# A change to a kernel

A Trainium2 kernel in raw Bass. Each change is traced through the code before it is run; then its result is given, and at the end why.

## The inputs

The reference program's inputs, by name, type and shape:

~~~text
L0_attn_x: float32 [4, 1024, 128]
L0_attn_wq: float32 [1, 128, 128]
L0_attn_wk: float32 [1, 128, 128]
L0_attn_wv: float32 [1, 128, 128]
L0_attn_wo: float32 [1, 128, 128]
L0_ffn_gate_weight: float32 [8, 128]
L0_ffn_W1: float32 [8, 128, 512]
L0_ffn_b1: float32 [8, 512]
L0_ffn_W2: float32 [8, 512, 128]
L0_ffn_b2: float32 [8, 128]
L0_ffn_Ws1: float32 [128, 512]
L0_ffn_bs1: float32 [512]
L0_ffn_Ws2: float32 [512, 128]
L0_ffn_bs2: float32 [128]
~~~

## The kernel

This version passes the check below. Parts that the changes do not touch are left out, as marked.

~~~python
from contextlib import ExitStack
import concourse.bass as bass
from concourse import mybir
ALU = mybir.AluOpType
ACT = mybir.ActivationFunctionType
AX = mybir.AxisListType
F32 = mybir.dt.float32
F32R = mybir.dt.float32r
BF16 = mybir.dt.bfloat16
I32 = mybir.dt.int32
P = 128
EPS = 1e-5
# ... lines 13 to 17 left out
RSQRT_MAGIC = 0x5F3759DF
def moe_layer(nc, x_in, wq_in, wk_in, wv_in, wo_in, gate_in, W1_in, b1_in, W2_in, b2_in,
              Ws1_in, bs1_in, Ws2_in, bs2_in, cos_in, sin_in, out):
    B, T, D = x_in.shape
    E, _, F = W1_in.shape
    assert D == P and F % P == 0 and T % 512 == 0
    TB = T // P
    NT = B * TB
    S = B * T
    NF = F // P
    K_TOP = 2 * S
    CH = 512
    NC = S // CH
    NE = E + 1
# ... lines 32 to 39 stand in the diff
    with ExitStack() as ctx:
        def sb(name, shape, dt):
            return ctx.enter_context(nc.sbuf_tensor(name, shape, dt))
        def pb(name, shape, dt):
            return ctx.enter_context(nc.psum_tensor(name, shape, dt))
        def sem(name):
            return ctx.enter_context(nc.semaphore(name))
        ident = sb("ident", [P, P], F32)
        ident_b = sb("ident_b", [P, P], BF16)
        mask_b = sb("mask_b", [P, P], BF16)
        before_b = sb("before_b", [P, P], BF16)
        ones_b = sb("ones_b", [P, P], BF16)
        pick_b = sb("pick_b", [P, E, P], BF16)
        costab = sb("costab", [P, T], F32)
        sintab = sb("sintab", [P, T], F32)
        w4 = sb("w4", [P, 4, D], F32)
        wvo = sb("wvo", [P, 3, D], F32)
        wp = sb("wp", [P, D], F32)
        rows = sb("rows", [NROWS, P], F32)
        cols = sb("cols", [P, NROWS], F32)
        gw_hi = sb("gw_hi", [P, P], F32R)
# ... lines 61 to 80 stand in the diff
        ra = sb("ra", [P, E, NT], F32)
        rb = sb("rb", [P, E, NT], F32)
        pow2 = sb("pow2", [P, E, NT], I32)
        rs = sb("rs", [P, 2, NT], F32)
        bit = sb("bit", [P, 32], I32)
        found = sb("found", [P, 1], I32)
        cand = sb("cand", [P, 1], I32)
        flag = sb("flag", [P, 1], I32)
        count_b = sb("count_b", [P, 1], BF16)
        count_f = sb("count_f", [P, 2], F32)
        eq_b = sb("eq_b", [P, E * NT], BF16)
        zeros = sb("zeros", [P, E * NT], F32)
        g_parts = sb("g_parts", [P, NT, 3, E], BF16)
        gT = sb("gT", [P, S], BF16)
        lgT = sb("lgT", [P, T], F32)
        w_raw = sb("w_raw", [P, 2, 2 * F], F32)
        w_hi = sb("w_hi", [P, 2, 2 * F], F32R)
        w_lo = sb("w_lo", [P, 2, 2 * F], F32R)
        h = [prob[:].rearrange("p a (f c) -> p (a f) c", c=CH), probT[:].rearrange("p a (f t) c -> p (a f) (t c)", f=2)]
        h_hi = sb("h_hi", [P, 2, NF, CH], F32R)
# ... lines 101 to 108 stand in the diff
        hbank = [big[f // 2][:, (f % 2) * 512:(f % 2) * 512 + 512] for f in range(NF)]
        s_w = sem("attention_weights_loaded")
        s_x = sem("x_loaded")
# ... lines 112 to 120 stand in the diff
        s_max = sem("row_max_ready")
        s_prob = sem("probs_ready")
        s_turn = sem("probs_turned")
        s_probT = sem("turned_probs_copied")
        s_att = sem("attention_tile_summed")
        s_x2 = sem("attention_added")
        s_hi2 = sem("normed2_hi_ready")
        s_lo2 = sem("normed2_lo_ready")
        s_lg = sem("logits_copied")
        s_lgT = sem("logits_turned")
        s_lgc = sem("logits_by_token_ready")
        s_gw = sem("gate_weight_ready")
# ... lines 133 to 143 left out
        s_gated = sem("expert_step_gated")
        s_acc = sem("expert_step_added")
        s_cnt = sem("count_ready")
        s_tot = sem("count_summed")
        s_gp = sem("gate_parts_ready")
        s_gt = sem("gate_parts_turned")
        s_gTc = sem("gate_parts_copied")
        s_fin = sem("result_turned")
        s_res = sem("result_added")
        s_out = sem("result_stored")
        s_dve = sem("vector_chain")
        s_pool0 = sem("pool_chain")
# ... lines 156 to 168 stand in the diff
            def w1_of(e):
                return W1_in[bass.ds(e, 1), :, :].rearrange("a d f -> d (a f)")
            def w2_of(e):
                return W2_in[bass.ds(e, 1), :, :].rearrange("a (c p) d -> p (a c) d", p=P)
            load_expert(0, Ws1_in, Ws2_in.rearrange("(c p) d -> p c d", p=P))
            sp.wait_ge(s_raw, 32)
            load_expert(1, w1_of(0), w2_of(0))
            with nc.sync.Fori(0, E // 2 - 1) as ep:
                for par in range(2):
                    sp.wait_ge(s_wlo, ep * 2 + (par + 2))
                    load_expert(par, w1_of(ep * 2 + (par + 1)), w2_of(ep * 2 + (par + 1)))
            sp.wait_ge(s_wlo, E)
            load_expert(0, w1_of(E - 1), w2_of(E - 1))
            for b in range(B):
                sp.wait_ge(s_res, b + 1)
                sp.dma_start(out[b, :, :].rearrange("(t p) d -> p t d", p=P),
                             x2[:, b * TB:(b + 1) * TB, :]).then_inc(s_out, 16)
            sp.wait_ge(s_out, 16 * B)
        @block.gpsimd
        def _(pool):
            g = nc.gpsimd
            n = [0]
            def then(ins):
                n[0] += 1
                ins.then_inc(s_pool0, 1)
                pool.wait_ge(s_pool0, n[0])
            then(g.memset(ident[:], 0.0))
            then(g.affine_select(out=ident[:], in_=ident[:], compare_op=ALU.not_equal, fill=1.0, base=0,
                                 pattern=[[-1, P]], channel_multiplier=1))
            g.tensor_copy(ident_b[:], ident[:]).then_inc(s_const, 1)
            then(g.memset(mask_b[:], 0.0))
            g.affine_select(out=mask_b[:], in_=mask_b[:], compare_op=ALU.is_ge, fill=MASKED, base=0,
                            pattern=[[-1, P]], channel_multiplier=1).then_inc(s_const, 1)
            g.memset(ones_b[:], 1.0).then_inc(s_const, 1)
            then(g.memset(before_b[:], 0.0))
            g.affine_select(out=before_b[:], in_=before_b[:], compare_op=ALU.is_ge, fill=1.0, base=0,
                            pattern=[[-1, P]], channel_multiplier=1).then_inc(s_const, 1)
            then(g.memset(pick_b[:], 0.0))
            for part in range(3):
                then(g.affine_select(out=pick_b[:], in_=pick_b[:], compare_op=ALU.not_equal, fill=1.0,
                                     base=-part * E, pattern=[[-1, E], [0, P]], channel_multiplier=1))
            g.memset(gw_hi[:].bitcast(F32), 0.0).then_inc(s_const, 1)
            g.memset(gw_lo[:].bitcast(F32), 0.0).then_inc(s_const, 1)
# ... lines 212 to 223 stand in the diff
                                ALU.subtract).then_inc(s_wlo, 1)
            def accumulate(done, c, par):
                pool.wait_ge(s_gated, done + 1)
                o = outT[:, bass.ds(c * CH, CH)]
                g.tensor_tensor(o, o, gated[:, par, :], ALU.add).then_inc(s_acc, 1)
            split_weights(0, 1)
            split_weights(1, 2)
            pool.wait_ge(s_acc, 2)
            with nc.gpsimd.Fori(0, NC // 2) as cp:
                for j in range(2):
                    accumulate(cp * 2 + j, cp * 2 + j, j)
            def expert(e, par, split):
# ... lines 236 to 239 left out
                with nc.gpsimd.Fori(1, NC // 2) as cp:
                    for j in range(2):
                        accumulate(e * NC + (cp * 2 + j), cp * 2 + j, j)
            with nc.gpsimd.Fori(0, E // 2 - 1) as ep:
                expert(ep * 2 + 1, 1, True)
                expert(ep * 2 + 2, 0, True)
            expert(E - 1, 1, True)
            expert(E, 0, False)
        @block.scalar
        def _(act):
            a = nc.scalar
            H = D // 2
            for j, w in ((0, wq_in), (2, wk_in)):
                w = w.rearrange("h m d -> m (h d)")
                act.dma_start(w4[:, j, :], w).then_inc(s_w, 16)
                act.dma_start(w4[:, j + 1, 0:H], w[:, H:D]).then_inc(s_w, 16)
                act.dma_start(w4[:, j + 1, H:D], w[:, 0:H]).then_inc(s_w, 16)
# ... lines 257 to 263 left out
            act.dma_start(costab[:], cos_in).then_inc(s_w, 16)
            act.dma_start(sintab[:], sin_in).then_inc(s_w, 16)
            act.wait_ge(s_w, 15 * 16)
            a.mul(w4[:, 0:2, :], w4[:, 0:2, :], QK_SCALE).then_inc(s_act0, 1)
            act.wait_ge(s_pe0, 1)
            a.copy(wvo[:, 1, :], turn[0][:, 0:P]).then_inc(s_act0, 1)
            act.wait_ge(s_pe0, 2)
            a.copy(cols[:], turn[1][:, 0:NROWS]).then_inc(s_act0, 1)
            act.wait_ge(s_act0, 3)
            act.wait_ge(s_const, 6)
            a.copy(gw_hi[:, 0:E], cols[:, ROWS_GW:NROWS]).then_inc(s_act0, 1)
            act.wait_ge(s_pe0, 3)
            a.copy(wp[:], turn[0][:, 0:P]).then_inc(s_act0, 1)
# ... lines 277 to 307 stand in the diff
                for f in range(NF):
                    act.wait_ge(s_h, s * NF + (f + 1))
                    if after:
                        act.wait_ge(s_hilo, s * 2 + (f // 2 - 3))
                    a.activation(h[par][:, f, :], hbank[f], ACT.Gelu_apprx_tanh,
                                 bias=bias[:, f:f + 1]).then_inc(s_gelu, 1)
                if gates:
                    act.wait_ge(s_gbank, s + (1 - NC))
                    act.wait_ge(s_gated, s - 1)
                    a.copy(gate_bc[:, par, :], summ[0][:]).then_inc(s_gbc, 1)
            position(0, 0, cols[:, 0:NF], False, after=False)
            position(1, 1, cols[:, 0:NF], False, after=False)
            with nc.scalar.Fori(1, NC // 2) as cp:
                for j in range(2):
                    position(cp * 2 + j, j, cols[:, 0:NF], False)
            def expert(e, par, split):
                bias = bias_now[:, par, :]
                a.copy(bias, cols[:, bass.ds(e * NF, NF)]).then_inc(s_bias, 1)
                act.wait_ge(s_bias, e)
                position(e * NC, 0, bias, True)
                position(e * NC + 1, 1, bias, True)
# ... lines 329 to 331 left out
                with nc.scalar.Fori(1, NC // 2) as cp:
                    for j in range(2):
                        position(e * NC + (cp * 2 + j), j, bias, True)
            with nc.scalar.Fori(0, E // 2 - 1) as ep:
                expert(ep * 2 + 1, 1, True)
                expert(ep * 2 + 2, 0, True)
            expert(E - 1, 1, True)
            expert(E, 0, False)
        @block.tensor
        def _(pe):
            t = nc.tensor
            pe.wait_ge(s_const, 9)
            pe.wait_ge(s_w, 15 * 16)
            t.transpose(turn[0][:, 0:P], wvo[:, 0, :], ident[:]).then_inc(s_pe0, 1)
            t.transpose(turn[1][:, 0:NROWS], rows[:], ident[0:NROWS, 0:NROWS]).then_inc(s_pe0, 1)
# ... lines 347 to 424 stand in the diff
                return m
            def hidden(c, s, w, f, first=False):
                if not first:
                    pe.wait_ge(s_gelu, s * NF + (f + 1 - NF))
                at = bass.ds(c * CH, CH)
                split_products(hbank[f], w, f * P, (xT_hi[:, at], xT_lo[:, at]), True, True).then_inc(s_h, 1)
            def output(s, w, par, f):
                if f % 2 == 0:
                    pe.wait_ge(s_hilo, s * 2 + (f // 2 + 1))
                m = split_products(turn[par][:], w, F + f * P, (h_hi[:, par, f, :], h_lo[:, par, f, :]),
                                   f == 0, f == NF - 1)
# ... lines 436 to 438 left out
            for f in range(NF):
                hidden(0, 0, 0, f, first=True)
            def count(n):
                pe.wait_ge(s_cnt, n)
                t.matmul(summ[1][:, 0:1], ones_b[:], count_b[:], start=True, stop=True).then_inc(s_tot, 1)
            with nc.tensor.Fori(0, NBIT // 10) as r:
# ... lines 445 to 465 left out
            t.matmul(summ[0][:, 0:E * NT], before_b[:], eq_b[:], start=True, stop=True)
            t.matmul(summ[0][:, E * NT:2 * E * NT], ones_b[:], eq_b[:], start=True, stop=True).then_inc(s_tot, 1)
            pe.wait_ge(s_gp, 1)
            for n in range(4):
                if n >= 2:
                    pe.wait_ge(s_gTc, n - 1)
                for i in range(NT // 4):
                    m = t.transpose(summ[n % 2][0:3 * E, :].bitcast(BF16)[:, i * P:(i + 1) * P],
                                    g_parts[:, n * (NT // 4) + i, :, :].rearrange("p a e -> p (a e)"), ident_b[:])
                m.then_inc(s_gt, 1)
            def position(e, c, s, w, par, w_before):
# ... lines 477 to 479 left out
                t.matmul(summ[0][:], pick_b[:, bass.ds(e - 1, 1), :].rearrange("p a m -> p (a m)"),
                         gT[:, bass.ds(c * CH, CH)], start=True, stop=True).then_inc(s_gbank, 1)
                for f in range(NF):
                    output(s - 1, w_before, 1 - par, f)
            def expert(e, w):
# ... lines 485 to 487 left out
                with nc.tensor.Fori(1, NC // 2) as cp:
                    for j in range(2):
                        position(e, cp * 2 + j, e * NC + (cp * 2 + j), w, j, w)
            with nc.tensor.Fori(0, E // 2) as ep:
# ... lines 492 to 495 left out
            for b in range(B):
                if b == 0:
                    pe.wait_ge(s_gelu, NE * NC * NF)
                pe.wait_ge(s_acc, 2 + NC * E + 2 * (b + 1))
                if b >= 2:
                    pe.wait_ge(s_res, b - 1)
                for i in range(TB):
                    m = t.transpose(big[b % 2][:, i * P:(i + 1) * P],
                                    outT[:, (b * TB + i) * P:(b * TB + i + 1) * P], ident[:])
                m.then_inc(s_fin, 1)
        @block.vector
        def _(dve):
            vec = nc.vector
            class Chain:
                def __init__(self, base):
                    self.base, self.n = base, 0
                def then(self, ins):
                    self.n += 1
                    ins.then_inc(s_dve, 1)
                    dve.wait_ge(s_dve, self.base + self.n)
            start = Chain(0)
            for n in range(NBIT):
                m = vec.memset(bit[:, n:n + 1], 1 << (NBIT - 1 - n))
            start.then(m)
            start.then(vec.memset(found[:], 0))
            dve.wait_ge(s_act0, 4)
            vec.tensor_tensor(gw_lo[:, 0:E], cols[:, ROWS_GW:NROWS], gw_hi[:, 0:E].bitcast(F32),
# ... lines 523 to 592 stand in the diff
                vec.tensor_copy(h_hi[:, par, fs, :], h[par][:, fs, :]).then_inc(s_hp, 1)
            def lo_part(s, par, half):
                dve.wait_ge(s_hp, s * 2 + (half + 1))
                fs = slice(2 * half, 2 * half + 2)
                vec.tensor_tensor(h_lo[:, par, fs, :], h[par][:, fs, :], h_hi[:, par, fs, :].bitcast(F32),
                                  ALU.subtract).then_inc(s_hilo, 1)
            def gate(s, e, par, slot):
                dve.wait_ge(s_y, s + 1)
                dve.wait_ge(s_acc, s + 1)
                vec.scalar_tensor_tensor(gated[:, par, :], turn[par][:], cols[:, bass.ds(ROWS_B2 + e, 1)],
                                         gate_bc[:, slot, :], ALU.add, ALU.mult).then_inc(s_gated, 1)
            chain = Chain(base)
# ... lines 605 to 608 left out
            dve.wait_ge(s_lgc, B)
            by_token = "p e t -> p t e"
            def spread(v_):
                return v_.unsqueeze(1).to_broadcast([P, E, NT])
            chain.then(vec.tensor_reduce(rs[:, 0, :], lg[:].rearrange(by_token), AX.X, ALU.max))
            chain.then(vec.tensor_tensor(ra[:], lg[:], spread(rs[:, 0, :]), ALU.subtract))
            chain.then(vec.tensor_scalar(ra[:], ra[:], -100.0, None, ALU.max))
            chain.then(vec.tensor_scalar(rb[:], ra[:], LOG2E, ROUND, ALU.mult, ALU.add))
            chain.then(vec.tensor_scalar(rb[:], rb[:], ROUND, -127.0, ALU.subtract, ALU.max))
            chain.then(vec.tensor_scalar(pow2[:], rb[:], 127.0, 8388608.0, ALU.add, ALU.mult))
            chain.then(vec.scalar_tensor_tensor(ra[:], rb[:], -LN2_HI, ra[:], ALU.mult, ALU.add))
            chain.then(vec.scalar_tensor_tensor(ra[:], rb[:], -LN2_LO, ra[:], ALU.mult, ALU.add))
            fact = [1.0, 1.0, 2.0, 6.0, 24.0, 120.0, 720.0, 5040.0]
            chain.then(vec.tensor_scalar(rb[:], ra[:], 1.0 / fact[7], None, ALU.mult))
            for d in range(6, 0, -1):
                chain.then(vec.scalar_tensor_tensor(rb[:], rb[:], 1.0 / fact[d], ra[:], ALU.add, ALU.mult))
            chain.then(vec.scalar_tensor_tensor(rb[:], rb[:], 1.0, pow2[:].bitcast(F32), ALU.add, ALU.mult))
            chain.then(vec.tensor_reduce(rs[:, 0, :], rb[:].rearrange(by_token), AX.X, ALU.add))
            chain.then(vec.reciprocal(rs[:, 1, :], rs[:, 0, :]))
            chain.then(vec.tensor_tensor(lg[:], rb[:], spread(rs[:, 1, :]), ALU.mult))
            flat = "p e t -> p (e t)"
            scores, ra_ = lg[:].rearrange(flat), ra[:].rearrange(flat)
            def bit_try(n, chain):
                b_n = bit[:, bass.ds(n, 1)]
                chain.then(vec.tensor_tensor(cand[:], found[:], b_n, ALU.bitwise_or))
                vec.tensor_scalar(ra_, scores, cand[:].bitcast(F32), None, ALU.is_ge, ALU.add,
                                  accum_out=count_b[:]).then_inc(s_cnt, 1)
            def bit_keep(n, chain):
                dve.wait_ge(s_tot, n + 1)
                chain.then(vec.tensor_scalar(flag[:], summ[1][:, 0:1], float(K_TOP), bit[:, bass.ds(n, 1)],
                                             ALU.is_ge, ALU.mult))
                chain.then(vec.tensor_tensor(found[:], found[:], flag[:], ALU.bitwise_or))
            base += chain.n
            with nc.vector.Fori(0, NBIT // 10) as r:
                chain = Chain(r * 30 + base)
                for j in range(2):
                    s, par = r * 2 + (1 + j), (1 + j) % 2
                    for n, work in enumerate((hi_part, lo_part, hi_part, lo_part, None)):
# ... lines 647 to 652 left out
                assert chain.n == 30
            chain = Chain(base + 3 * NBIT)
            limit = found[:].bitcast(F32)
            vec.tensor_scalar(ra_, scores, limit, None, ALU.is_gt, ALU.add, accum_out=count_b[:]).then_inc(s_cnt, 1)
            vec.tensor_scalar(eq_b[:], scores, limit, None, ALU.is_equal).then_inc(s_cnt, 1)
# ... lines 658 to 662 left out
            before, inside = summ[0][:, 0:E * NT], summ[0][:, E * NT:2 * E * NT]
            chain.then(vec.tensor_tensor_scan(ra_, inside, zeros[:], 0.0, ALU.add, ALU.add))
            chain.then(vec.tensor_tensor(ra_, ra_, inside, ALU.subtract))
            chain.then(vec.tensor_tensor(ra_, ra_, before, ALU.add))
            chain.then(vec.tensor_copy(count_f[:, 0:1], summ[1][:, 0:1]))
            chain.then(vec.tensor_scalar(ra_, ra_, count_f[:, 0:1], float(K_TOP), ALU.add, ALU.is_lt))
            chain.then(vec.tensor_tensor(ra_, ra_, eq_b[:], ALU.mult))
            chain.then(vec.scalar_tensor_tensor(ra_, scores, limit, ra_, ALU.is_gt, ALU.add))
            chain.then(vec.tensor_tensor(ra_, ra_, scores, ALU.mult))
            part = [g_parts[:, :, n, :].rearrange("p t e -> p e t") for n in range(3)]
            chain.then(vec.tensor_copy(part[0], ra[:]))
            chain.then(vec.tensor_tensor(rb[:], ra[:], part[0], ALU.subtract))
            chain.then(vec.tensor_copy(part[1], rb[:]))
            chain.then(vec.tensor_tensor(ra[:], rb[:], part[1], ALU.subtract))
            vec.tensor_copy(part[2], ra[:]).then_inc(s_gp, 1)
            for n in range(4):
                dve.wait_ge(s_gt, n + 1)
                m = vec.tensor_copy(gT[0:3 * E, n * (S // 4):(n + 1) * (S // 4)],
                                    summ[n % 2][0:3 * E, :].bitcast(BF16))
# ... lines 682 to 684 left out
            def position(e, s, par, first):
# ... lines 686 to 688 left out
                if not first:
# ... lines 690 to 694 left out
            def expert(e):
                position(e, e * NC, 0, True)
                position(e, e * NC + 1, 1, False)
                with nc.vector.Fori(1, NC // 2) as cp:
                    for j in range(2):
                        position(e, e * NC + (cp * 2 + j), j, False)
            with nc.vector.Fori(0, E // 2) as ep:
# ... lines 702 to 704 left out
            gate(NE * NC - 1, E, 1, 1)
            for b in range(B):
                dve.wait_ge(s_fin, b + 1)
                o = x2[:, b * TB:(b + 1) * TB, :].rearrange("p t d -> p (t d)")
                vec.tensor_tensor(o, o, big[b % 2][:], ALU.add).then_inc(s_res, 1)
def rotation_tables(T, D, base=10000.0):
    import numpy as np
    half = D // 2
    freqs = np.power(np.float32(base), -np.arange(half, dtype=np.float32) / np.float32(half)).astype(np.float32)
    angles = (freqs[:, None] * np.arange(T, dtype=np.float32)[None, :]).astype(np.float32)
# ... lines 715 to 718 left out
def kernel(**inputs):
# ... lines 720 to 724 left out
    B, T, D = arrays['L0_attn_x'].shape
    arrays['cos'], arrays['sin'] = rotation_tables(T, D)
    args = [nc.dram_tensor(name, a.shape, mybir.dt.from_np(a.dtype), kind="ExternalInput").ap()
            for name, a in arrays.items()]
    args.append(nc.dram_tensor("out", (B, T, D), F32, kind="ExternalOutput").ap())
# ... lines 730 to 732 left out
~~~

## The check

Each version is built for the chip and then run in the instruction-level simulator with its race detector on. The run must end, and the outputs must be finite and agree with the reference within bounds. A version can fail by a data race, a semaphore race, a deadlock, NaN or inf, wrong values, a read of memory that it has not written, or a refusal by the build. The simulator fills memory that was never written with NaN and refuses most reads of bytes that still belong to an earlier tile.

## Change 1, to the kernel above

~~~diff
--- before.py
+++ after.py
@@ -32,8 +32,7 @@
     QK_SCALE = 1.0 / D
     NBIT = 30
     assert NC == 8 and E % 2 == 0 and TB == 8 and NBIT == 5 * (NC - 2)
-    RING = TB + 8
-    R_XN, R_Q, R_QS, R_K, R_KS, R_V, R_S, R_XN2, R_LG = 0, 1, 2, 3, 4, 5, 6, 6 + TB, 7 + TB
+    ORDER = [TB - 1 - n // 2 if n % 2 == 0 else n // 2 for n in range(TB)]
     TURNS = sum((i + 4) // 4 for i in range(TB))
     ROWS_B1, ROWS_B2, ROWS_GW = 0, NE * NF, NE * NF + NE
     NROWS = ROWS_GW + E
@@ -61,20 +60,24 @@
         gw_lo = sb("gw_lo", [P, P], F32R)
         x2 = sb("x2", [P, NT, D], F32)
         xn = sb("xn", [P, TB, D], F32)
+        xn2 = sb("xn2", [P, TB, D], F32)
         xnT = sb("xnT", [P, T], F32)
         q = sb("q", [P, T], F32)
         k = sb("k", [P, T], F32)
-        qk_sin = sb("qk_sin", [P, T], F32)
         v = sb("v", [P, TB, D], F32)
         prob = sb("prob", [P, 2, T], F32)
         probT = sb("probT", [P, 2, TB, P], F32)
         neg_max = sb("neg_max", [P, TB], F32)
         row_sum = sb("row_sum", [P, TB], F32)
         row_inv = sb("row_inv", [P, TB], F32)
-        stats = sb("stats", [P, TB, 6], F32)
-        mv = sb("mv", [P, TB, 2], F32)
-        nw = sb("nw", [P, 4, TB], F32)
-        nwi = sb("nwi", [P, TB], I32)
+        stats = sb("stats", [P, NT, 6], F32)
+        mv = sb("mv", [P, NT, 2], F32)
+        stats2 = sb("stats2", [P, TB, 6], F32)
+        mv2 = sb("mv2", [P, TB, 2], F32)
+        inv1 = sb("inv1", [P, NT], F32)
+        inv2 = sb("inv2", [P, TB], F32)
+        nw = sb("nw", [P, 3, NT], F32)
+        nwi = sb("nwi", [P, NT], I32)
         xT_hi = sb("xT_hi", [P, S], F32R)
         xT_lo = sb("xT_lo", [P, S], F32R)
         lg = sb("lg", [P, E, NT], F32)
@@ -101,8 +104,11 @@
         h_lo = sb("h_lo", [P, 2, NF, CH], F32R)
         bias_now = sb("bias_now", [P, 2, NF], F32)
         gate_bc = sb("gate_bc", [P, 2, CH], F32)
+        nothing_v = sb("nothing_v", [P, 1], F32)
+        nothing = sb("nothing", [P, 1], F32)
         gated = sb("gated", [P, 2, CH], F32)
         outT = sb("outT", [P, S], F32)
+        q_cos, q_sin, k_cos, k_sin = (outT[:, n * T:(n + 1) * T] for n in range(4))
         big = [pb(f"big{i}", [P, 1024], F32) for i in range(2)]
         turn = [pb(f"turn{i}", [P, 512], F32) for i in range(2)]
         summ = [pb(f"summ{i}", [P, 512], F32) for i in range(2)]
@@ -112,9 +118,18 @@
         s_const = sem("constants_ready")
         s_pe0 = sem("setup_products_done")
         s_act0 = sem("setup_copies_done")
-        s_xn = sem("normed_ready")
-        s_big = sem("scores_slot_filled")
-        s_xnT = sem("normed_turned")
+        s_xr = sem("x_of_later_batches_loaded")
+        s_ln1 = sem("statistics1_ready")
+        s_ln2 = sem("statistics2_ready")
+        s_xn = sem("normed1_ready")
+        s_xn2 = sem("normed2_ready")
+        s_xnp = sem("normed1_turned")
+        s_xnT = sem("normed1_turned_copied")
+        s_xn2p = sem("normed2_turned")
+        s_proj = sem("projection_summed")
+        s_vp = sem("values_summed")
+        s_lgp = sem("logits_summed")
+        s_s = sem("scores_summed")
         s_rot = sem("rotation_part_ready")
         s_qk = sem("query_or_key_ready")
         s_v = sem("values_ready")
@@ -156,13 +171,9 @@
         block = ctx.enter_context(nc.Block())
         @block.sync
         def _(sp):
-            def load_batch(b):
-                sp.dma_start(x2[:, bass.ds(b * TB, TB), :],
-                             x_in[bass.ds(b, 1), :, :].rearrange("a (t p) d -> p (a t) d", p=P)).then_inc(s_x, 16)
-            load_batch(0)
-            with nc.sync.Fori(1, B) as b:
-                sp.wait_ge(s_x, b * 16)
-                load_batch(b)
+            sp.dma_start(x2[:, 0:TB, :], x_in[0, :, :].rearrange("(t p) d -> p t d", p=P)).then_inc(s_x, 16)
+            sp.dma_start(x2[:, TB:NT, :],
+                         x_in[1:B, :, :].rearrange("b (t p) d -> p (b t) d", p=P)).then_inc(s_xr, 16)
             def load_expert(par, w1, w2):
                 sp.dma_start(w_raw[:, par, 0:F], w1).then_inc(s_raw, 16)
                 sp.dma_start(w_raw[:, par, F:2 * F].rearrange("p (c d) -> p c d", d=D), w2).then_inc(s_raw, 16)
@@ -212,12 +223,42 @@
             g.memset(gT[:].bitcast(F32), 0.0).then_inc(s_const, 1)
             g.memset(gate_bc[:, 1, :], 1.0).then_inc(s_const, 1)
             g.memset(zeros[:], 0.0).then_inc(s_const, 1)
+            def tile_of(b, i):
+                return x2[:, bass.ds(b * TB + i, 1), :].rearrange("p a d -> p (a d)")
+            def scale1(b):
+                for i in range(TB):
+                    g.tensor_scalar(xn[:, i, :], tile_of(b, i), mv[:, bass.ds(b * TB + i, 1), 0],
+                                    inv1[:, bass.ds(b * TB + i, 1)], ALU.subtract, ALU.mult).then_inc(s_xn, 1)
+            def scale2(b):
+                pool.wait_ge(s_ln2, b + 1)
+                g.memset(nothing[:], 0.0)
+                for i in range(TB):
+                    g.tensor_scalar(xn2[:, i, :], tile_of(b, i), mv2[:, i, 0:1], inv2[:, i:i + 1],
+                                    ALU.subtract, ALU.mult).then_inc(s_xn2, 1)
+            def add_query(b):
+                pool.wait_ge(s_rot, b * 4 + 2)
+                g.tensor_tensor(q[:], q_cos, q_sin, ALU.add).then_inc(s_qk, 1)
+            pool.wait_ge(s_ln1, 1)
+            scale1(0)
+            add_query(0)
+            pool.wait_ge(s_ln1, 2)
+            def batch(b, post, prep):
+                if prep:
+                    pool.wait_ge(s_xnp, b + 1)
+                    g.memset(nothing[:], 0.0)
+                    scale1(b + 1)
+                if post:
+                    scale2(b - 1)
+                if prep:
+                    pool.wait_ge(s_s, b * TB + TB)
+                    add_query(b + 1)
+            batch(0, False, True)
+            with nc.gpsimd.Fori(1, B - 1) as b:
+                batch(b, True, True)
+            batch(B - 1, True, False)
+            scale2(B - 1)
             for half in range(2):
                 g.memset(outT[:, half * (S // 2):(half + 1) * (S // 2)], 0.0).then_inc(s_acc, 1)
-            with nc.gpsimd.Fori(0, B) as b:
-                for j, t in enumerate((q, k)):
-                    pool.wait_ge(s_rot, b * 4 + (2 * j + 2))
-                    g.tensor_tensor(t[:], t[:], qk_sin[:], ALU.add).then_inc(s_qk, 1)
             def split_weights(par, n_whi):
                 pool.wait_ge(s_whi, n_whi)
                 g.tensor_tensor(w_lo[:, par, :], w_raw[:, par, :], w_hi[:, par, :].bitcast(F32),
@@ -277,31 +318,50 @@
             def split_weights(par, n_raw):
                 act.wait_ge(s_raw, n_raw)
                 a.copy(w_hi[:, par, :], w_raw[:, par, :]).then_inc(s_whi, 1)
-            with nc.scalar.Fori(0, B) as b:
-                act.wait_ge(s_big, b * RING + (R_XN + 1))
-                a.copy(xnT[:], big[R_XN % 2][:]).then_inc(s_xnT, 1)
-                act.wait_ge(s_big, b * RING + (R_V + 1))
-                a.copy(v[:].rearrange("p t d -> p (t d)"), big[R_V % 2][:]).then_inc(s_v, 1)
+            def turn_copy(b):
+                act.wait_ge(s_xnp, b + 1)
+                a.copy(xnT[:], big[1][:]).then_inc(s_xnT, 1)
+            def hi_copy(b):
+                act.wait_ge(s_xn2p, b + 1)
+                a.copy(xT_hi[:, bass.ds(b * T, T)], big[1][:]).then_inc(s_hi2, 1)
+            def logits_copy(b):
+                act.wait_ge(s_lgp, b + 1)
+                a.copy(lgT[:], big[1][:]).then_inc(s_lg, 1)
+            def exps(b, n):
+                i = ORDER[n]
+                act.wait_ge(s_max, b * TB + (n + 1))
+                a.activation(prob[:, n % 2, 0:(i + 1) * P], big[0][:, 0:(i + 1) * P], ACT.Exp,
+                             bias=neg_max[:, i:i + 1], accum_out=row_sum[:, i:i + 1]).then_inc(s_prob, 1)
+            def batch(b, post, prep):
+                exps(b, 0)
+                act.wait_ge(s_vp, b + 1)
+                a.copy(v[:].rearrange("p t d -> p (t d)"), big[1][:]).then_inc(s_v, 1)
                 used = 0
-                for i in range(TB + 1):
-                    if i < TB:
-                        n = (i + 1) * P
-                        act.wait_ge(s_max, b * TB + (i + 1))
-                        a.activation(prob[:, i % 2, 0:n], big[(R_S + i) % 2][:, 0:n], ACT.Exp,
-                                     bias=neg_max[:, i:i + 1],
-                                     accum_out=row_sum[:, i:i + 1]).then_inc(s_prob, 1)
-                    if i:
-                        j = i - 1
-                        if j >= 2:
-                            act.wait_ge(s_att, b * TB + (j - 1))
-                        for lo in range(0, j + 1, 4):
-                            m = min(4, j + 1 - lo)
-                            act.wait_ge(s_turn, b * TURNS + (used + 1))
-                            a.copy(probT[:, j % 2, lo:lo + m, :].rearrange("p t c -> p (t c)"),
-                                   turn[used % 2][:, 0:m * P]).then_inc(s_probT, 1)
-                            used += 1
-                act.wait_ge(s_big, b * RING + (R_XN2 + 1))
-                a.copy(xT_hi[:, bass.ds(b * T, T)], big[R_XN2 % 2][:]).then_inc(s_hi2, 1)
+                for n in range(TB):
+                    i = ORDER[n]
+                    if n >= 2:
+                        act.wait_ge(s_att, b * TB + (n - 1))
+                    for lo in range(0, i + 1, 4):
+                        m = min(4, i + 1 - lo)
+                        act.wait_ge(s_turn, b * TURNS + (used + 1))
+                        a.copy(probT[:, n % 2, lo:lo + m, :].rearrange("p t c -> p (t c)"),
+                               turn[used % 2][:, 0:m * P]).then_inc(s_probT, 1)
+                        used += 1
+                    if n + 1 < TB:
+                        exps(b, n + 1)
+                    if n == 0 and prep:
+                        turn_copy(b + 1)
+                    if n == 1 and post:
+                        hi_copy(b - 1)
+                    if n == 6 and post:
+                        logits_copy(b - 1)
+            turn_copy(0)
+            batch(0, False, True)
+            with nc.scalar.Fori(1, B - 1) as b:
+                batch(b, True, True)
+            batch(B - 1, True, False)
+            hi_copy(B - 1)
+            logits_copy(B - 1)
             split_weights(0, 32)
             split_weights(1, 64)
             def position(s, par, bias, gates, after=True):
@@ -347,78 +407,115 @@
             pe.wait_ge(s_act0, 2)
             t.matmul(turn[0][:, 0:P], wvo[:, 1, :], wvo[:, 2, :], start=True, stop=True).then_inc(s_pe0, 1)
             pe.wait_ge(s_act0, 5)
-            with nc.tensor.Fori(0, B) as b:
+            def turn_normed(b):
                 for i in range(TB):
-                    pe.wait_ge(s_xn, b * (2 * TB) + (i + 1))
-                    m = t.transpose(big[R_XN % 2][:, i * P:(i + 1) * P], xn[:, i, :], ident[:])
-                m.then_inc(s_big, 1)
-                pe.wait_ge(s_xnT, b + 1)
-                for use, w in ((R_Q, 0), (R_QS, 1), (R_K, 2), (R_KS, 3)):
-                    if use >= R_Q + 2:
-                        pe.wait_ge(s_rot, b * 4 + (use - R_Q - 1))
-                    for c in range(T // 512):
-                        m = t.matmul(big[use % 2][:, c * 512:(c + 1) * 512], w4[:, w, :],
-                                     xnT[:, c * 512:(c + 1) * 512], start=True, stop=True)
-                    m.then_inc(s_big, 1)
-                pe.wait_ge(s_rot, b * 4 + 3)
+                    pe.wait_ge(s_xn, b * TB + (i + 1))
+                    m = t.transpose(big[1][:, i * P:(i + 1) * P], xn[:, i, :], ident[:])
+                m.then_inc(s_xnp, 1)
+            def turn_normed2(b):
                 for i in range(TB):
-                    m = t.matmul(big[R_V % 2][:, i * P:(i + 1) * P], xnT[:, i * P:(i + 1) * P], wp[:],
+                    pe.wait_ge(s_xn2, b * TB + (i + 1))
+                    m = t.transpose(big[1][:, i * P:(i + 1) * P], xn2[:, i, :], ident[:])
+                m.then_inc(s_xn2p, 1)
+            def project(w, slot):
+                for c in range(T // 512):
+                    m = t.matmul(big[slot][:, c * 512:(c + 1) * 512], w4[:, w, :],
+                                 xnT[:, c * 512:(c + 1) * 512], start=True, stop=True)
+                m.then_inc(s_proj, 1)
+            def values():
+                for i in range(TB):
+                    m = t.matmul(big[1][:, i * P:(i + 1) * P], xnT[:, i * P:(i + 1) * P], wp[:],
                                  start=True, stop=True)
-                m.then_inc(s_big, 1)
-                def scores(i):
-                    if i == 0:
-                        pe.wait_ge(s_qk, b * 2 + 2)
-                    elif i == 1:
-                        pe.wait_ge(s_v, b + 1)
-                    else:
-                        pe.wait_ge(s_prob, b * TB + (i - 1))
-                    slot = big[(R_S + i) % 2]
-                    n = (i + 1) * P
-                    for c in range(0, n, 512):
-                        m = min(512, n - c)
-                        t.matmul(slot[:, c:c + m], q[:, i * P:(i + 1) * P], k[:, c:c + m],
-                                 start=True, stop=(c + m < n))
-                    t.matmul(slot[:, i * P:n], ident_b[:], mask_b[:], start=False, stop=True).then_inc(s_big, 1)
+                m.then_inc(s_vp, 1)
+            def logits(b):
+                for c in range(T // 512):
+                    at = bass.ds(b * T + c * 512, 512)
+                    for n, (gg, xx) in enumerate(((gw_hi, xT_hi), (gw_hi, xT_lo), (gw_lo, xT_hi))):
+                        m = t.matmul(big[1][:, c * 512:(c + 1) * 512], gg[:], xx[:, at],
+                                     start=(n == 0), stop=(n == 2))
+                m.then_inc(s_lgp, 1)
+            def turn_logits(b):
+                pe.wait_ge(s_lg, b + 1)
+                for i in range(TB):
+                    m = t.matmul(summ[0][:, 256 + i * E:256 + (i + 1) * E], lgT[:, i * P:(i + 1) * P],
+                                 ident[:, 0:E], start=True, stop=True)
+                m.then_inc(s_lgT, 1)
+            def scores(b, n):
+                i = ORDER[n]
+                for c in range(0, (i + 1) * P, 512):
+                    m = min(512, (i + 1) * P - c)
+                    t.matmul(big[0][:, c:c + m], q[:, i * P:(i + 1) * P], k[:, c:c + m],
+                             start=True, stop=(c + m < (i + 1) * P))
+                t.matmul(big[0][:, i * P:(i + 1) * P], ident_b[:], mask_b[:],
+                         start=False, stop=True).then_inc(s_s, 1)
+            def batch(b, post, prep):
+                pe.wait_ge(s_qk, b * 2 + 2)
+                scores(b, 0)
+                values()
                 used = 0
-                scores(0)
-                for i in range(TB):
-                    if i + 1 < TB:
-                        scores(i + 1)
-                    pe.wait_ge(s_prob, b * TB + (i + 1))
+                for n in range(TB):
+                    i = ORDER[n]
+                    pe.wait_ge(s_prob, b * TB + (n + 1))
                     first = used
                     for lo in range(0, i + 1, 4):
                         if used >= 2:
                             pe.wait_ge(s_probT, b * TURNS + (used - 1))
                         for j in range(lo, min(lo + 4, i + 1)):
                             m = t.transpose(turn[used % 2][:, (j - lo) * P:(j - lo + 1) * P],
-                                            prob[:, i % 2, j * P:(j + 1) * P], ident[:])
+                                            prob[:, n % 2, j * P:(j + 1) * P], ident[:])
                         m.then_inc(s_turn, 1)
                         used += 1
-                    if i >= 2:
-                        pe.wait_ge(s_x2, b * TB + (i - 1))
+                    if n + 1 < TB:
+                        scores(b, n + 1)
+                    if n == 0:
+                        pe.wait_ge(s_v, b + 1)
+                    if n >= 2:
+                        pe.wait_ge(s_x2, b * TB + (n - 1))
                     for j in range(i + 1):
                         if j % 4 == 0:
                             pe.wait_ge(s_probT, b * TURNS + (first + j // 4 + 1))
-                        m = t.matmul(summ[i % 2][:, 0:P], probT[:, i % 2, j, :], v[:, j, :],
+                        m = t.matmul(summ[n % 2][:, 0:P], probT[:, n % 2, j, :], v[:, j, :],
                                      start=(j == 0), stop=(j == i))
                     m.then_inc(s_att, 1)
-                for i in range(TB):
-                    pe.wait_ge(s_xn, b * (2 * TB) + (TB + i + 1))
-                    m = t.transpose(big[R_XN2 % 2][:, i * P:(i + 1) * P], xn[:, i, :], ident[:])
-                m.then_inc(s_big, 1)
-                pe.wait_ge(s_hi2, b + 1)
-                pe.wait_ge(s_lo2, b + 1)
-                for c in range(T // 512):
-                    at = bass.ds(b * T + c * 512, 512)
-                    for n, (gg, xx) in enumerate(((gw_hi, xT_hi), (gw_hi, xT_lo), (gw_lo, xT_hi))):
-                        m = t.matmul(big[R_LG % 2][:, c * 512:(c + 1) * 512], gg[:], xx[:, at],
-                                     start=(n == 0), stop=(n == 2))
-                m.then_inc(s_big, 1)
-                pe.wait_ge(s_lg, b + 1)
-                for i in range(TB):
-                    m = t.matmul(summ[0][:, i * E:(i + 1) * E], lgT[:, i * P:(i + 1) * P], ident[:, 0:E],
-                                 start=True, stop=True)
-                m.then_inc(s_lgT, 1)
+                    if n == 0 and prep:
+                        turn_normed(b + 1)
+                    if n == 1 and post:
+                        if prep:
+                            pe.wait_ge(s_xnT, b + 2)
+                        turn_normed2(b - 1)
+                    if 2 <= n < 6 and prep:
+                        if n == 2:
+                            pe.wait_ge(s_xnT, b + 2)
+                            if post:
+                                pe.wait_ge(s_lo2, b)
+                        else:
+                            pe.wait_ge(s_rot, b * 4 + (2 + n - 1))
+                        project(n - 2, 1)
+                    if n == 6 and post:
+                        pe.wait_ge(s_hi2, b)
+                        pe.wait_ge(s_lo2, b)
+                        if prep:
+                            pe.wait_ge(s_rot, b * 4 + 8)
+                        logits(b - 1)
+                if post:
+                    turn_logits(b - 1)
+            turn_normed(0)
+            pe.wait_ge(s_xnT, 1)
+            project(0, 0)
+            project(1, 1)
+            pe.wait_ge(s_rot, 1)
+            project(2, 0)
+            pe.wait_ge(s_rot, 2)
+            project(3, 1)
+            batch(0, False, True)
+            with nc.tensor.Fori(1, B - 1) as b:
+                batch(b, True, True)
+            batch(B - 1, True, False)
+            turn_normed2(B - 1)
+            pe.wait_ge(s_hi2, B)
+            pe.wait_ge(s_lo2, B)
+            logits(B - 1)
+            turn_logits(B - 1)
             def split_products(out_ap, w, at, xs, first, last):
                 for n, (ww, xx) in enumerate(((w_hi, xs[0]), (w_hi, xs[1]), (w_lo, xs[0]))):
                     m = t.matmul(out_ap, ww[:, w, at:at + P], xx, start=(first and n == 0), stop=(last and n == 2))
@@ -523,70 +620,103 @@
                               ALU.subtract).then_inc(s_gw, 1)
             def tile_of(b, i):
                 return x2[:, bass.ds(b * TB + i, 1), :].rearrange("p a d -> p (a d)")
-            def normalise(b, chain):
-                vec.memset(nw[:, 3, 0:1], 0.0)
-                for i in range(TB):
+            NEWTON = 12
+            def inverse_root(out, var, n, chain):
+                w, y, z = nw[:, 0, 0:n], nw[:, 1, 0:n], nw[:, 2, 0:n]
+                chain.then(vec.tensor_scalar(w, var, EPS, None, ALU.add))
+                chain.then(vec.tensor_scalar(nwi[:, 0:n], w.bitcast(I32), 1, None, ALU.logical_shift_right))
+                chain.then(vec.tensor_scalar(y.bitcast(I32), nwi[:, 0:n], -1.0, float(RSQRT_MAGIC), ALU.mult, ALU.add))
+                for r in range(3):
+                    chain.then(vec.tensor_tensor(z, y, w, ALU.mult))
+                    chain.then(vec.scalar_tensor_tensor(z, z, -0.5, y, ALU.mult, ALU.mult))
+                    if r < 2:
+                        chain.then(vec.scalar_tensor_tensor(y, z, 1.5, y, ALU.add, ALU.mult))
+                return vec.scalar_tensor_tensor(out, z, 1.5, y, ALU.add, ALU.mult)
+            def statistics(tiles, chain):
+                for i in tiles:
+                    m = vec.bn_stats(stats[:, i, :], x2[:, i, :])
+                chain.then(m)
+                for i in tiles:
                     m = vec.bn_aggr(mv[:, i, :], stats[:, i, :])
                 chain.then(m)
-                w, y, z = nw[:, 0, :], nw[:, 1, :], nw[:, 2, :]
-                chain.then(vec.tensor_scalar(w, mv[:, :, 1], EPS, None, ALU.add))
-                chain.then(vec.tensor_scalar(nwi[:], w.bitcast(I32), 1, None, ALU.logical_shift_right))
-                chain.then(vec.tensor_scalar(y.bitcast(I32), nwi[:], -1.0, float(RSQRT_MAGIC), ALU.mult, ALU.add))
-                for _ in range(3):
-                    chain.then(vec.tensor_tensor(z, y, w, ALU.mult))
-                    chain.then(vec.scalar_tensor_tensor(z, z, -0.5, y, ALU.mult, ALU.mult))
-                    chain.then(vec.scalar_tensor_tensor(y, z, 1.5, y, ALU.add, ALU.mult))
+            def rotate(j, slot, n):
+                dve.wait_ge(s_proj, n)
+                vec.tensor_tensor((q_cos, q_sin, k_cos, k_sin)[j], big[slot][:], (costab, sintab)[j % 2][:],
+                                  ALU.mult).then_inc(s_rot, 1)
+            def add_key(b):
+                dve.wait_ge(s_rot, b * 4 + 4)
+                vec.tensor_tensor(k[:], k_cos, k_sin, ALU.add).then_inc(s_qk, 1)
+            def row_max(b, n):
+                i = ORDER[n]
+                dve.wait_ge(s_s, b * TB + (n + 1))
+                vec.tensor_reduce(neg_max[:, i:i + 1], big[0][:, 0:(i + 1) * P], AX.X, ALU.max,
+                                  negate=True).then_inc(s_max, 1)
+            def statistics2(b, chain):
                 for i in range(TB):
-                    vec.tensor_scalar(xn[:, i, :], tile_of(b, i), mv[:, i, 0:1], nw[:, 1, i:i + 1],
-                                      ALU.subtract, ALU.mult).then_inc(s_xn, 1)
-            LINKS = 2 * (1 + 1 + 3 + 9) + TB
-            first = start.n
-            with nc.vector.Fori(0, B) as b:
-                chain = Chain(b * LINKS + first)
-                dve.wait_ge(s_x, b * 16 + 16)
-                for i in range(TB):
-                    m = vec.bn_stats(stats[:, i, :], tile_of(b, i))
+                    m = vec.bn_aggr(mv2[:, i, :], stats2[:, i, :])
                 chain.then(m)
-                normalise(b, chain)
-                for use, dst, tab in ((R_Q, q, costab), (R_QS, qk_sin, sintab),
-                                      (R_K, k, costab), (R_KS, qk_sin, sintab)):
-                    dve.wait_ge(s_big, b * RING + (use + 1))
-                    if use == R_KS:
-                        dve.wait_ge(s_qk, b * 2 + 1)
-                    vec.tensor_tensor(dst[:], big[use % 2][:], tab[:], ALU.mult).then_inc(s_rot, 1)
-                def row_max(i):
-                    dve.wait_ge(s_big, b * RING + (R_S + i + 1))
-                    vec.tensor_reduce(neg_max[:, i:i + 1], big[(R_S + i) % 2][:, 0:(i + 1) * P], AX.X, ALU.max,
-                                      negate=True).then_inc(s_max, 1)
-                row_max(0)
-                for i in range(TB):
-                    if i + 1 < TB:
-                        row_max(i + 1)
-                    if i:
-                        dve.wait_ge(s_x2, b * TB + i)
-                    dve.wait_ge(s_prob, b * TB + (i + 1))
-                    chain.then(vec.reciprocal(row_inv[:, i:i + 1], row_sum[:, i:i + 1]))
-                    dve.wait_ge(s_att, b * TB + (i + 1))
-                    vec.scalar_tensor_tensor(tile_of(b, i), summ[i % 2][:, 0:P], row_inv[:, i:i + 1],
-                                             tile_of(b, i), ALU.mult, ALU.add).then_inc(s_x2, 1)
-                    if i:
-                        vec.bn_stats(stats[:, i - 1, :], tile_of(b, i - 1))
-                dve.wait_ge(s_x2, b * TB + TB)
-                vec.memset(nw[:, 3, 0:1], 0.0)
-                chain.then(vec.bn_stats(stats[:, TB - 1, :], tile_of(b, TB - 1)))
-                normalise(b, chain)
-                assert chain.n == LINKS, chain.n
-                dve.wait_ge(s_big, b * RING + (R_XN2 + 1))
+                inverse_root(inv2[:], mv2[:, :, 1], TB, chain).then_inc(s_ln2, 1)
+            def low_part(b):
+                dve.wait_ge(s_xn2p, b + 1)
                 dve.wait_ge(s_hi2, b + 1)
                 at = bass.ds(b * T, T)
-                vec.tensor_tensor(xT_lo[:, at], big[R_XN2 % 2][:], xT_hi[:, at].bitcast(F32),
-                                  ALU.subtract).then_inc(s_lo2, 1)
-                dve.wait_ge(s_big, b * RING + (R_LG + 1))
-                vec.tensor_copy(lgT[:], big[R_LG % 2][:]).then_inc(s_lg, 1)
+                vec.tensor_tensor(xT_lo[:, at], big[1][:], xT_hi[:, at].bitcast(F32), ALU.subtract).then_inc(s_lo2, 1)
+            def logits_by_token(b):
                 dve.wait_ge(s_lgT, b + 1)
                 vec.tensor_copy(lg[:, :, bass.ds(b * TB, TB)],
-                                summ[0][:, 0:TB * E].rearrange("p (t e) -> p e t", e=E)).then_inc(s_lgc, 1)
-            base = first + B * LINKS
+                                summ[0][:, 256:256 + TB * E].rearrange("p (t e) -> p e t", e=E)).then_inc(s_lgc, 1)
+            def batch(b, post, prep, chain):
+                row_max(b, 0)
+                if post:
+                    statistics2(b - 1, chain)
+                for n in range(TB):
+                    i = ORDER[n]
+                    if n + 1 < TB:
+                        row_max(b, n + 1)
+                    if n == 2 and post:
+                        low_part(b - 1)
+                    if 3 <= n < 7 and prep:
+                        rotate(n - 3, 1, b * 4 + (4 + n - 2))
+                    if n == 7 and prep:
+                        dve.wait_ge(s_s, b * TB + TB)
+                        add_key(b + 1)
+                    if n:
+                        dve.wait_ge(s_x2, b * TB + n)
+                    dve.wait_ge(s_prob, b * TB + (n + 1))
+                    chain.then(vec.reciprocal(row_inv[:, i:i + 1], row_sum[:, i:i + 1]))
+                    dve.wait_ge(s_att, b * TB + (n + 1))
+                    vec.scalar_tensor_tensor(tile_of(b, i), summ[n % 2][:, 0:P], row_inv[:, i:i + 1],
+                                             tile_of(b, i), ALU.mult, ALU.add).then_inc(s_x2, 1)
+                    if n:
+                        vec.bn_stats(stats2[:, ORDER[n - 1], :], tile_of(b, ORDER[n - 1]))
+                dve.wait_ge(s_x2, b * TB + TB)
+                vec.memset(nothing_v[:], 0.0)
+                chain.then(vec.bn_stats(stats2[:, ORDER[TB - 1], :], tile_of(b, ORDER[TB - 1])))
+                vec.memset(nothing_v[:], 0.0)
+                if post:
+                    logits_by_token(b - 1)
+            dve.wait_ge(s_x, 16)
+            statistics(range(TB), start)
+            inverse_root(inv1[:, 0:TB], mv[:, 0:TB, 1], TB, start).then_inc(s_ln1, 1)
+            dve.wait_ge(s_xr, 16)
+            statistics(range(TB, NT), start)
+            for j in range(4):
+                rotate(j, j % 2, j + 1)
+            add_key(0)
+            inverse_root(inv1[:, TB:NT], mv[:, TB:NT, 1], NT - TB, start).then_inc(s_ln1, 1)
+            batch(0, False, True, start)
+            LINKS = 1 + NEWTON - 1 + TB + 1
+            first = start.n
+            with nc.vector.Fori(1, B - 1) as b:
+                chain = Chain((b - 1) * LINKS + first)
+                batch(b, True, True, chain)
+                assert chain.n == LINKS, chain.n
+            chain = Chain(first + LINKS * (B - 2))
+            batch(B - 1, True, False, chain)
+            statistics2(B - 1, chain)
+            low_part(B - 1)
+            logits_by_token(B - 1)
+            base = chain.base + chain.n
             def hi_part(s, par, half):
                 dve.wait_ge(s_gelu, s * NF + (2 * half + 2))
                 fs = slice(2 * half, 2 * half + 2)
~~~

### Trace

1. Inventory, in diff order.
- Constants: RING and the R_ slots go; ORDER comes in, [7,1,6,2,5,3,4,0] as n runs 0..7.
- Buffers: xn2, stats2, mv2, inv1, inv2 and nothing/nothing_v are added and qk_sin goes. q_cos..k_sin alias outT. nw is [P,3,NT].
- Semaphores: s_big is split into s_xnp, s_xn2p, s_proj, s_vp, s_lgp and s_s; s_xr, s_ln1, s_ln2 and s_xn2 are added.
- SP: one load for batch 0 (s_x), one for the rest (s_xr).
- Pool: scale1, scale2 and add_query, with the outT memsets after them.
- ACT: turn_copy, hi_copy, logits_copy and exps, interleaved.
- PE: big[0] holds scores and big[1] everything else; batch b also prepares b+1 and finishes b-1. Logits by token go to summ[0][:,256:].
- DVE: statistics, rotate, add_key, low_part and the chain counts.

2. Sizes. NC == 8 with CH 512 gives S = 4096; TB == 8 gives T = 1024, so B = 4 and NT = 32. The four outT aliases fill 4*1024 = 4096 columns exactly. Added SBUF per partition is xn2 4 KiB plus small arrays, against qk_sin's 4 KiB removed, so growth is small.

3. ORDER for n = 0,1,2,...: even n gives 7 - n//2 = 7,6,5,4; odd n gives n//2 = 0,1,2,3. So the ORDER is really [7,0,6,1,5,2,4,3], which corrects step 1. It is a permutation of 0..7. `TURNS` sums (i+4)//4 over i: 4*1 + 4*2 = 12, independent of order. PE and ACT both step `used` over ORDER the same way.

4. DVE chain per middle batch: statistics2 gives 1 for bn_aggr, plus inverse_root's chained ops: 3 + (2+1)+(2+1)+2 = 11. Then 8 reciprocals and 1 bn_stats make 21. LINKS = 1+12-1+8+1 = 21. For B = 4 the loop runs b = 1,2 and the next base is first + 2*21, as coded. The count closes.

5. Are the outT aliases still live when Pool clears outT? `scale2(B - 1)` waits `s_ln2` = 4, signalled by DVE after its last rotate and add_key, whose completions were already awaited through s_qk and the scores. Pool's own last add_query is covered the same way: PE awaits its `s_qk` before the scores that DVE waits for ahead of `s_ln2` = 4. Closed.

6. Is xn overwritten early? `pool.wait_ge(s_xnp, b + 1)` precedes scale1(b+1), and s_xnp follows the last transpose of xn for batch b. inv1 and mv for batches 1..3 are covered by `s_ln1` 2. xn2: scale2(b) waits s_ln2 = b+1, and DVE reaches that after row_max(b+1, 0), whose scores PE issues after the previous turn_normed2(b-1). Closed by s_s.

7. Are q and k overwritten while scores read them? Both add_query(b+1) and add_key(b+1) wait `s_s` = b*8 + 8, the last score product of batch b. PE needs s_qk = 2b+4 for the next batch, which needs both adds. Closed.

8. big[0]: scores(b, n+1) follow `s_prob` = b*8+n+1, meaning exps(n) has read it; exps itself followed row_max(n). The first scores of batch b+1 follow s_prob 8b+8. Closed.

9. big[1], start of a batch. values() is released by ACT through `s_v` at n = 0; turn_normed(b+1) writes, released by s_xnT = b+2 at n = 1; turn_normed2(b-1) writes, read by hi_copy and low_part. At n = 2 `s_lo2` = b releases it, and low_part itself waits s_hi2. project(0, 1) then writes. Closed to here.

10. big[1], the four projections. Does each projection wait for the rotation that reads the previous one? Rotations count one each on s_rot. Batch 0 uses 1..4: `pe.wait_ge(s_rot, 1)` stands before project(2, 0), after rotate 0. Batch b+1 therefore raises s_rot to 4b+5, 4b+6, 4b+7, 4b+8. This agrees with `s_rot, b * 4 + 2` in add_query and with `b * 4 + 8` before logits.
The wait inside the batch is `pe.wait_ge(s_rot, b * 4 + (2 + n - 1))`. With b = 0: n = 3 waits 4, n = 4 waits 5, n = 5 waits 6. The rotations that must have read big[1] bring 5, 6 and 7. With b = 1: waits 8, 9, 10 against needed 9, 10, 11. Each wait is one short.

11. Does another wait supply the missing order? At n = 3 PE waits s_prob 8b+4, the s_probT counts, and `s_x2` = 8b+2. DVE issues rotate(0) in its own n = 3 trip, after row_max(b,4) and after its wait for s_x2 = 8b+3. ACT's probT copies for n = 3 wait s_att 8b+2 and s_turn, and exps(4), the only ACT step that follows row_max(4), comes after them. So nothing PE waited for at project(1, 1) follows rotate(0). PE may write big[1] while DVE reads it in `big[slot][:]`, or before. s_proj orders rotate(0) after project(0) only; it does not hold project(1).
The Trainium skill's PSUM page says that a TensorE write and a VectorE read on one bank and quadrant at once are a collision and are not arbitrated. n = 4 and n = 5 have the same gap. In batch 0 this already occurs.

12. Could it hang instead? All the waits are lower than they need be, so nothing blocks more; s_proj only rises faster. Values could come out wrong, but the unordered accesses exist whatever the timing, and the detector meets them during batch 0, before any output.

13. Another bank: turn_logits(b-1) writes summ[0][:,256:512], while DVE reads summ[0][:,0:128] for n = 6. PE's last s_x2 wait is 8b+6, covering n = 5, and s_lg follows exps(7), whose row_max(7) precedes that n = 6 read. No printed wait requires x2 = 8b+7 before turn_logits. This looks like a second possible gap of the same kind, first reached in batch 1.

14. Semaphore sharing: s_qk is raised by Pool and DVE, but PE waits for the full pair and neither can raise it for batch b+1 before s_s = 8b+8, past that wait. s_rot, s_proj and s_s each have one writer. Closed.

15. Forecast. The certain fault is the s_rot threshold one too low at n = 3, 4 and 5, which leaves project(1..3, 1) unordered with the rotations reading big[1]. The race detector should report PE's write against DVE's read in batch 0. Wrong values are the second possibility.

Verdict before the run: it fails with a data race (chance of passing: 3 in 100).

### Result

The version failed with a data race.

~~~text
PsumBankConflict: PSUM bank conflict (core 0): DVE READ(big1) and the earlier PE WRITE(big1) both use PSUM bank 2, partitions 0-31, and nothing orders them: the earlier instruction is PE instruction #87 and engine DVE is only synchronized with PE instructions through #84.
Prior Instruction I-1710 :  PE Matmult wait:S[rotation_part_ready]>=4 out=[dt.float32@big1_set:[[1024, 128], [1, 512]]] in=[dt.float32@xnT_set:[[1024, 128], [1, 512]], dt.float32@w4_set+128:[[512, 128], [1, 128]]] start_tensor_calc=True stop_tensor_calc=True tile_size=(128, 128) tile_position=(0, 0) 
Current Instruction I-3309 : DVE TensorTensor wait:S[projection_summed]>=5 out=[dt.float32@outT_set:[[4096, 128], [1, 1024]]] in=[dt.float32@big1_set:[[1024, 128], [1, 1024]], dt.float32@costab_set:[[1024, 128], [1, 1024]]] op=AluOpType.mult  update:S[rotation_part_ready]++1
~~~

## Why change 1 failed

Another version passed the same check. Against the failing version (the hunks that bear on the fault; 8 others are left out):

~~~diff
--- before.py
+++ after.py
@@ -489,7 +460,7 @@
                             if post:
                                 pe.wait_ge(s_lo2, b)
                         else:
-                            pe.wait_ge(s_rot, b * 4 + (2 + n - 1))
+                            pe.wait_ge(s_rot, b * 4 + (n + 2))
                         project(n - 2, 1)
                     if n == 6 and post:
                         pe.wait_ge(s_hi2, b)
@@ -498,6 +469,7 @@
                             pe.wait_ge(s_rot, b * 4 + 8)
                         logits(b - 1)
                 if post:
+                    pe.wait_ge(s_x2, b * TB + (TB - 1))
                     turn_logits(b - 1)
             turn_normed(0)
             pe.wait_ge(s_xnT, 1)
~~~

Inside `batch`, all four projections for batch b+1 go to `big[1]`. project(w, 1), with w = n - 2, may therefore start only after rotation w - 1 has read the slot, when `s_rot` is 4(b+1) + w = 4b + n + 2. The line `pe.wait_ge(s_rot, b * 4 + (2 + n - 1))` asks for 4b + n + 1.

In batch 0 at n = 3 it asks for 4, which the preamble's four rotations already supplied. PE then issues project(1, 1). This is the reported Matmult, with `rotation_part_ready]>=4` and `w4_set+128`. The reported DVE instruction is rotate(0): `projection_summed]>=5`, `big1`, `costab`. Its wait covers project(0, 1) only, so nothing orders it with the next write of bank 2.

The original kernel alternated `big[use % 2]`, so waiting one rotation further back was enough there; with a single slot it is not.

The repair's `b * 4 + (n + 2)` gives 5, 6 and 7 and restores the order, which is a cure. The deciding rule is the code's reuse of one slot, `big[1]`. The Trainium skill's PSUM page adds that the hardware does not arbitrate a TensorE write against a VectorE read of one bank and quadrant. A chip could collide or overwrite the query projection before rotate(0) reads it (not run).

The trace in hindsight. The forecast was right, by the right cause. Step 10 decided it, and the message shows its wait of 4.

False words:
- Step 1: "[7,1,6,2,5,3,4,0]"; the order is [7,0,6,1,5,2,4,3], as step 3 says.
- Step 1: "big[1] everything else"; the preamble's project(0, 0) and project(2, 0) use `big[0]`.
- Step 11: rotate(0) comes "after its wait for s_x2 = 8b+3"; it stands before that wait, and the latest one passed is 8b+2.
- Step 11: exps(4) is "the only ACT step that follows row_max(4)"; exps(5) to exps(7) follow it too.
- Step 13: "summ[0][:,256:512]"; turn_logits writes 8*E columns from 256. The slices up to `2 * E * NT` must fit in the 512 columns of summ[0], so E is at most 8 and the write ends at column 320 or earlier. It is still the same bank as the n = 6 read.

The gap stands regardless. Step 13's second fault is real by the code, though the run stopped earlier. The passing version closes it with `pe.wait_ge(s_x2, b * TB + (TB - 1))`, value 8b+7, which covers the n = 6 read.

To carry over. When a change moves work from two alternating PSUM slots to one, recompute each reuse wait from the last reader of that slot, counting the increments already made before the loop; a threshold copied from the two-slot scheme can be one short.
